# Retention, two windowed attention layers, causal attention and gated feed-forward layers

A Trainium2 kernel in raw Bass, and a series of changes to it. Each change is traced through the code, then its result is given.

The kernel runs two trips, each over two sequences of 512 rows held as eight groups of 128, through a retention layer, two window layers with GELU feed-forwards, a causal attention and a gated MLP. Every engine has its own instruction stream, and hand-placed semaphores order the streams; `link` makes the DVE wait for its own previous instruction. The activations stay in `xi` and `xM`, while each phase carves scratch buffers out of one `arena`. The PE takes PSUM banks through `take`, which rotates over seven banks, uses the eighth on request, and waits for the counts that release a bank's last contents. `phase_end` drains the engines and holds them until all have finished a phase.

## The inputs

The reference program's inputs, by name, type and shape:

~~~text
L0_attn_x: float32 [4, 512, 128]
L0_attn_Wq: float32 [128, 128]
L0_attn_bq: float32 [128]
L0_attn_Wk: float32 [128, 128]
L0_attn_bk: float32 [128]
L0_attn_Wv: float32 [128, 256]
L0_attn_bv: float32 [256]
L0_attn_Wg: float32 [128, 256]
L0_attn_bg: float32 [256]
L0_attn_Wo: float32 [256, 128]
L0_attn_bo: float32 [128]
L0_ffn_wqkv: float32 [2, 128, 1536]
L0_ffn_q_scale: float32 [2, 64]
L0_ffn_k_scale: float32 [2, 64]
L0_ffn_wo: float32 [2, 512, 128]
L0_ffn_ln_g: float32 [2, 128]
L0_ffn_ln_b: float32 [2, 128]
L0_ffn_w1: float32 [2, 128, 682]
L0_ffn_b1: float32 [2, 682]
L0_ffn_w2: float32 [2, 341, 128]
L0_ffn_b2: float32 [2, 128]
L1_attn_Wk: float32 [128, 128]
L1_attn_Wq: float32 [128, 128]
L1_attn_Wv: float32 [128, 128]
L1_attn_Wo: float32 [128, 128]
L1_attn_bo: float32 [128]
L1_attn_kln_g: float32 [8]
L1_attn_kln_b: float32 [8]
L1_attn_qln_g: float32 [8]
L1_attn_qln_b: float32 [8]
L1_ffn_w1_w: float32 [512, 128]
L1_ffn_w1_s: float32 [512]
L1_ffn_w2_w: float32 [512, 128]
L1_ffn_w2_s: float32 [512]
L1_ffn_h1_w: float32 [512, 512]
L1_ffn_h1_s: float32 [512]
L1_ffn_h2_w: float32 [512, 512]
L1_ffn_h2_s: float32 [512]
L1_ffn_w3_w: float32 [128, 512]
L1_ffn_w3_s: float32 [128]
~~~

## The kernel

This version passes the check below. Parts that the changes do not touch are left out, as marked.

~~~python
from contextlib import ExitStack
import concourse.bass as bass
from concourse import mybir
ALU = mybir.AluOpType
ACT = mybir.ActivationFunctionType
F32 = mybir.dt.float32
F32R = mybir.dt.float32r
BF16 = mybir.dt.bfloat16
AX = mybir.AxisListType.X
P = 128
S = 512
NT = 4
G = 8
D = 128
H1, K1, V1 = 16, 8, 16
H2, D2, WIN = 8, 64, 64
HID = 341
KB = [128, 128, 85]
H3, D3 = 16, 8
EPS = 1e-5
def offsets(parts):
    at, out = 0, {}
    for name, width in parts:
        out[name] = (at, width)
        at += width
    return out, at
WEIGHTS, WEIGHTS_WIDTH = offsets(
# ... lines 28 to 32 left out
WEIGHT_CUTS = [0, WEIGHTS["qkv2_0"][0], WEIGHTS["qkv2_1"][0], WEIGHTS["f1"][0], WEIGHTS_WIDTH]
ROWS, ROWS_WIDTH = offsets(
    [("bvg1", 512), ("bo1", D), ("b2_0", D), ("b2_1", D), ("bo3", D), ("s3", D),
     ("g3", 256), ("b3", 256), ("qs0", 256), ("qs1", 256)])
CONSTS, CONSTS_WIDTH = offsets(
# ... lines 38 to 40 left out
def build(nc, x, wts, rows, consts, out):
    with ExitStack() as ctx:
        def sb(name, shape, dt=F32):
            return ctx.enter_context(nc.sbuf_tensor(name, shape, dt))
        def sem(name):
            return ctx.enter_context(nc.semaphore(name))
        W = sb("weights", [P, WEIGHTS_WIDTH])
        R = sb("rowconsts", [P, ROWS_WIDTH])
        C = sb("consts_sb", [P, CONSTS_WIDTH])
# ... lines 50 to 66 left out
        ARENA = 19900
        arena = sb("arena", [P, ARENA])
        def carve(sizes):
            offs, end = offsets(sizes)
            assert end <= ARENA, end
            return {k: arena[:, a:a + w] for k, (a, w) in offs.items()}
        def w_(name):
            a, n = WEIGHTS[name]
            return W[:, a:a + n]
        def r_(name):
            a, n = ROWS[name]
            return R[:, a:a + n]
        def c_(name):
            a, n = CONSTS[name]
            return C[:, a:a + n]
        ident = c_("ident")
        VW = H1 * (V1 + 1)
# ... lines 84 to 105 left out
        VA = H2 * (D2 + 1)
# ... lines 107 to 126 left out
        NSLOT = 8
# ... lines 128 to 131 left out
        QS = a3["QS"].rearrange("p (g h r) -> p g h r", g=G, h=H3)
        KS = a3["KS"].rearrange("p (g h r) -> p g h r", g=G, h=H3)
# ... lines 134 to 150 left out
        psum = [ctx.enter_context(nc.psum_tensor(f"bank{i}", [P, 512], F32)) for i in range(8)]
# ... lines 152 to 157 left out
        cleared = []
        def counter(name):
            s = sem(name)
            cleared.append(s)
            return s
        phase_done = counter("phase_done")
        x_loaded = [counter(f"x_loaded{b}") for b in range(2)]
        stored = counter("stored")
        dve_step = counter("dve_step")
        pool_step = counter("pool_step")
        pe_xT, xT_ready = counter("pe_xT"), counter("xT_ready")
        var_ready, rstd_ready = counter("var_ready"), counter("rstd_ready")
        xM_ready = counter("xM_ready")
        (pe_qk1, qk1_scaled, qkT_ready, pe_vg, gate_pre, gate_ready, pe_kM, kM_ready, ones_ready, xb1_ready,
         qx_ready, pe_sc, PT1_ready, pe_o1, pe_kv, state_ready, on_ready, cen_ready, gvar_ready, grstd_ready,
         cg_ready, y_ready, pe_yT, yT_ready, pe_wo1, z1_ready) = (counter(n) for n in (
             "pe_qk1", "qk1_scaled", "qkT_ready", "pe_vg", "gate_pre", "gate_ready", "pe_kM", "kM_ready",
             "ones_ready", "xb1_ready", "qx_ready", "pe_sc", "PT1_ready", "pe_o1", "pe_kv", "state_ready",
             "on_ready", "cen_ready", "gvar_ready", "grstd_ready", "cg_ready", "y_ready", "pe_yT", "yT_ready",
             "pe_wo1", "z1_ready"))
        (pads_ready, pe_hT, hT_ready, pe_q, pe_k, pe_v, sq_ready, ss_ready, rn_ready, qn_ready, swapped_ready,
         rot_ready, pe_qT, pe_kT, qT_ready, kz_ready, vA_ready, pe_S, sm_ready, smx_ready, P_ready, pe_PT,
         PT2_ready, pe_O, o_ready, pe_oT, oT_ready, pe_wo2, xa_ready, pe_hs, hn_ready, pe_wg, pe_wa, gel_ready,
         hh_ready, xb2_ready, pe_w2, xf_ready) = (counter(n) for n in (
             "pads_ready", "pe_hT", "hT_ready", "pe_q", "pe_k", "pe_v", "sq_ready", "ss_ready", "rn_ready",
             "qn_ready", "swapped_ready", "rot_ready", "pe_qT", "pe_kT", "qT_ready", "kz_ready", "vA_ready",
             "pe_S", "sm_ready", "smx_ready", "P_ready", "pe_PT", "PT2_ready", "pe_O", "o_ready", "pe_oT",
             "oT_ready", "pe_wo2", "xa_ready", "pe_hs", "hn_ready", "pe_wg", "pe_wa", "gel_ready", "hh_ready",
             "xb2_ready", "pe_w2", "xf_ready"))
        vS_landed = [counter(f"vS_landed{i}") for i in range(4)]
        (strips_blank, pe_qkv3, cen3_ready, v3_ready, var3_ready, rs3_ready, strips_ready, pe_qS, pe_kS, qS_ready,
         kxa_ready, kxd_ready, pe_A, mx_ready, negmax_ready, pe_qS2, qS2_ready, pe_B, E_ready, pe_V, oS_ready,
         pe_oS, oN_ready, pe_oN, oNT_ready, pe_wo3, z3_ready) = (counter(n) for n in (
             "strips_blank", "pe_qkv3", "cen3_ready", "v3_ready", "var3_ready", "rs3_ready", "strips_ready",
             "pe_qS", "pe_kS", "qS_ready", "kxa_ready", "kxd_ready", "pe_A", "mx_ready", "negmax_ready",
             "pe_qS2", "qS2_ready", "pe_B", "E_ready", "pe_V", "oS_ready", "pe_oS", "oN_ready", "pe_oN",
             "oNT_ready", "pe_wo3", "z3_ready"))
        xb3_ready = counter("xb3_ready")
        (pe_f1, pe_f2, silu_ready, h0_ready, pe_h1, h1_ready, pe_h2, h2_ready, pe_w3, z4_scaled, out_ready) = (
            counter(n) for n in ("pe_f1", "pe_f2", "silu_ready", "h0_ready", "pe_h1", "h1_ready", "pe_h2",
                                 "h2_ready", "pe_w3", "z4_scaled", "out_ready"))
        place = {}
        last = [None] * 8
        turn = [0]
        def take(pe, key, until, bank=None):
            if bank is None:
                bank = turn[0] % 7
                turn[0] += 1
            for s, v in last[bank] or []:
                pe.wait_ge(s, v)
            last[bank] = until
            place[key] = bank
            return psum[bank]
        def held(key):
            return psum[place[key]]
        def hn_seen(n):
            l, g = divmod(n, G)
            return (2 + G) * l + 2 + g + 1
        def phase_end(eng, k):
            eng.drain().then_inc(phase_done, 1)
            eng.wait_ge(phase_done, 4 * k)
        def pair_end(eng, it):
            eng.drain().then_inc(arrived, 1)
            eng.wait_ge(go, it + 1)
            eng.sem_inc(settle)
        PASS_A = [(t, h, n, (t + 1) * P) for t, n in ((0, 4), (1, 2), (2, 1), (3, 1)) for h in range(0, 4, n)]
        PASS_B = [(t, h, n, (NT - t) * P) for t, n in ((0, 1), (1, 1), (2, 2), (3, 4)) for h in range(0, 4, n)]
        NA, NB = len(PASS_A), len(PASS_B)
# ... lines 226 to 232 left out
        def tile(t):
            return slice(1 + t * P, 1 + (t + 1) * P)
        block = ctx.enter_context(nc.Block())
        @block.tensor
        def _(pe):
            def transposes(bank, sources, n=None):
                for i, src in enumerate(sources):
                    mm = pe.transpose(bank[:, i * P:(i + 1) * P], src, ident)
                return mm
            def features(c, b, ready, count):
                bank = take(pe, ("xT", c), [(xT_ready, c + 1)])
                pe.wait_ge(ready, count)
                transposes(bank, [xM[:, 4 * b + t, :] for t in range(NT)]).then_inc(pe_xT, 1)
# ... lines 246 to 263 left out
                def scores(g):
                    b, t = divmod(g, NT)
                    pe.wait_ge(qx_ready, g + 1)
                    for c in range(4):
                        bank = take(pe, ("sc", g, c), [(PT1_ready, 4 * g + c + 1)])
                        pe.matmul(bank[:], kT1[:, b, t * P:(t + 1) * P], qx1[:, 4 * c:4 * c + 4, :],
                                  start=True, stop=True).then_inc(pe_sc, 1)
# ... lines 271 to 308 left out
            def window_layer(l):
                src = xM if l == 0 else xi
                for s in range(G + 3):
                    g = s - 1
                    if 0 <= g < G:
                        n = G * l + g
                        pe.wait_ge(rot_ready, n + 1)
                        bank = take(pe, ("qT", n), [(qT_ready, n + 1)])
                        transposes(bank, [qk2[:, g % 2, i * P:(i + 1) * P] for i in range(4)]).then_inc(pe_qT, 1)
                        bank = take(pe, ("kT", n), [(kz_ready, n + 1)])
                        transposes(bank, [qk2[:, g % 2, 512 + i * P:512 + (i + 1) * P] for i in range(4)])\
                            .then_inc(pe_kT, 1)
                    g = s
                    if g < G:
                        n = G * l + g
                        b, t = divmod(g, NT)
                        if t == 0:
                            i = 4 * l + b
                            bank = take(pe, ("hT", i), [(hT_ready, i + 1)])
                            if l == 0:
                                pe.wait_ge(xM_ready, NT * (b + 1))
                            else:
                                pe.wait_ge(xf_ready, NT * (b + 1))
# ... lines 332 to 391 left out
            def gelu_layer(l):
                for g in range(G):
                    n = G * l + g
                    pe.wait_ge(xa_ready, n + 1)
                    bank = take(pe, ("hs", n), [(hn_ready, n + 1)])
                    mm = pe.matmul(bank[:, 0:64], c_("shift"), xi[:, g, 64:P], start=True, stop=(g % NT == 0))
                    if g % NT:
                        mm = pe.matmul(bank[:, 0:64], c_("carry"), xi[:, g - 1, 64:P], start=False, stop=True)
                    mm.then_inc(pe_hs, 1)
                    if g >= 1:
                        normed(l, g - 1)
                normed(l, G - 1)
                for b in range(2):
                    pe.wait_ge(hT_ready, 4 * l + 2 + b + 1)
                    for kb, K in enumerate(KB):
                        i = 3 * (2 * l + b) + kb
                        for name, at, done, until in (("wg", HID, pe_wg, gel_ready), ("wa", 0, pe_wa, hh_ready)):
                            bank = take(pe, (name, i), [(until, i + 1)])
                            pe.matmul(bank[0:K, :], w_(f"w1_{l}")[:, at + kb * P:at + kb * P + K],
                                      hT[:, b, 1:S + 1], start=True, stop=True).then_inc(done, 1)
                for g in range(G):
                    n = G * l + g
                    b, t = divmod(g, NT)
                    if t == 0:
                        pe.wait_ge(hh_ready, 3 * (2 * l + b) + 3)
                    bank = take(pe, ("w2", n), [(xf_ready, n + 1)])
                    for kb, K in enumerate(KB):
                        mm = pe.matmul(bank[:, 0:P], hh2[0:K, b, kb, t * P:(t + 1) * P],
                                       w_(f"w2_{l}")[0:K, kb * P:(kb + 1) * P], start=(kb == 0), stop=(kb == 2))
                    mm.then_inc(pe_w2, 1)
            def normed(l, g):
                n = G * l + g
                b, t = divmod(g, NT)
                i = 4 * l + 2 + b
                if t == 0:
                    take(pe, ("hT", i), [(hT_ready, i + 1)], bank=7)
                pe.wait_ge(hn_ready, n + 1)
                mm = pe.transpose(held(("hT", i))[:, t * P:(t + 1) * P], hn2[:, g % 2, :], ident)
                mm.then_inc(pe_hT, 1)
            def causal():
# ... lines 432 to 439 left out
                def strips(u):
                    b, quad = divmod(u, 4)
                    pe.wait_ge(strips_ready, NT * (b + 1))
                    for name, src, done, until in (
                            ("qS", QS, pe_qS, [(qS_ready, u + 1)]),
                            ("kS", KS, pe_kS, [(kxd_ready, u + 1)])):
                        bank = take(pe, (name, u), until)
                        transposes(bank, [src[:, 4 * b + t, 4 * quad:4 * quad + 4, :].rearrange("p h r -> p (h r)")
                                          for t in range(NT)]).then_inc(done, 1)
# ... lines 449 to 461 left out
                def strips_shifted(u):
                    b, quad = divmod(u, 4)
                    pe.wait_ge(negmax_ready, u + 1)
                    bank = take(pe, ("qS2", u), [(qS2_ready, u + 1)])
                    transposes(bank, [QS[:, 4 * b + t, 4 * quad:4 * quad + 4, :].rearrange("p h r -> p (h r)")
                                      for t in range(NT)]).then_inc(pe_qS2, 1)
# ... lines 468 to 491 left out
                def head_outputs(u):
                    bank = take(pe, ("oS", u), [(oN_ready, u + 1)])
                    pe.wait_ge(oS_ready, u + 1)
                    transposes(bank, [oS3[:, t * P:(t + 1) * P] for t in range(NT)]).then_inc(pe_oS, 1)
                LAG = 3
# ... lines 497 to 570 left out
        def _(dve):
            steps = [0]
            def link(ins):
                steps[0] += 1
                ins.then_inc(dve_step, 1)
                dve.wait_ge(dve_step, steps[0])
            def norm_stats(k, parts):
                for i, part in enumerate(parts):
                    link(dve.bn_stats(stats[:, 6 * i:6 * i + 6], part))
                link(dve.bn_aggr(meanvar[:, k % 4, :], stats[:, 0:6 * len(parts)]))
                dve.tensor_scalar(vareps[:, k % 4:k % 4 + 1], meanvar[:, k % 4, 1:2], EPS, None, ALU.add)\
                    .then_inc(var_ready, 1)
            def norm_apply(k, dst, src):
                dve.wait_ge(rstd_ready, k + 1)
                return dve.tensor_scalar(dst, src, meanvar[:, k % 4, 0:1], rstd[:, k % 4:k % 4 + 1],
                                         ALU.subtract, ALU.mult)
            def retention():
                dve.memset(v1[:, :, :, V1:V1 + 1], 1.0).then_inc(ones_ready, 1)
                for b in range(2):
                    for kind in range(4):
# ... lines 591 to 594 left out
                        dve.scalar_tensor_tensor(out=scaled1[:, kind, :], in0=held(("qk1", i))[:],
                                                 scalar=w_("bqk1")[:, kind:kind + 1],
                                                 in1=c_("rot1")[:, kind * S:(kind + 1) * S],
                                                 op0=ALU.add, op1=ALU.mult).then_inc(qk1_scaled, 1)
                    for t in range(NT):
                        g = 4 * b + t
# ... lines 601 to 604 left out
                        dve.tensor_tensor(gate1[:, g, :], held(("vg", g))[:, 256:512], r_("bvg1")[:, 256:512],
                                          ALU.add).then_inc(gate_pre, 1)
                def expand(g):
                    b, t = divmod(g, NT)
# ... lines 609 to 624 left out
                def update_state(g):
# ... lines 626 to 631 left out
                    else:
                        link(dve.tensor_tensor(tmp, held(("kv", g))[:, 0:VW], c_("statemask"), ALU.mult))
                        dve.scalar_tensor_tensor(out=state[:, b, :], in0=state[:, b, :], scalar=c_("chunkdecay"),
                                                 in1=tmp, op0=ALU.mult, op1=ALU.add).then_inc(state_ready, 1)
                def normalise(g):
                    o = held(("o1", g))[:, 0:VW].rearrange("p (h d) -> p h d", h=H1)
# ... lines 638 to 645 left out
                    link(dve.reciprocal(den, den))
                    dve.tensor_tensor(on1[:], o[:, :, 0:V1], den.to_broadcast([P, H1, V1]), ALU.mult)\
                        .then_inc(on_ready, 1)
                    dve.wait_ge(on_ready, g + 1)
                    link(dve.tensor_reduce(a1["mu"], on1[:], AX, ALU.add))
                    link(dve.tensor_scalar(mu, mu, 1.0 / V1, None, ALU.mult))
                    if g >= 2:
                        dve.wait_ge(cg_ready, g - 1)
                    dve.tensor_tensor(cen1[:, g % 2], on1[:], mu.to_broadcast([P, H1, V1]), ALU.subtract)\
                        .then_inc(cen_ready, 1)
                    dve.wait_ge(cen_ready, g + 1)
                    link(dve.tensor_tensor(sq1[:], cen1[:, g % 2], cen1[:, g % 2], ALU.mult))
                    link(dve.tensor_reduce(a1["mu"], sq1[:], AX, ALU.add))
                    dve.tensor_scalar(gvar1[:, g % 2, :], a1["mu"], 1.0 / V1, EPS, ALU.mult, ALU.add)\
                        .then_inc(gvar_ready, 1)
                def gated(g):
                    dve.wait_ge(grstd_ready, g + 1)
                    dve.wait_ge(cg_ready, g + 1)
                    if g >= 2:
                        dve.wait_ge(pe_yT, g - 1)
                    dve.tensor_tensor(y1[:, g % 2, :].rearrange("p (h d) -> p h d", h=H1), cg1[:, g % 2],
                                      grstd1[:, g % 2, :].unsqueeze(2).to_broadcast([P, H1, V1]), ALU.mult)\
                        .then_inc(y_ready, 1)
                def residual(g):
                    dve.wait_ge(pe_wo1, g + 1)
                    dve.wait_ge(xb1_ready, 1)
                    if g >= 2:
                        dve.wait_ge(xM_ready, g - 1)
                    dve.tensor_tensor(z1[:, g % 2, :], held(("wo1", g))[:, 0:P], xi[:, g, :], ALU.add)\
                        .then_inc(z1_ready, 1)
                    dve.wait_ge(z1_ready, g + 1)
                    norm_stats(LN1 + g, [z1[:, g % 2, :]])
                expand(0)
                for s in range(G + 5):
                    if s < G:
                        masked(s)
                    if s + 1 < G:
                        expand(s + 1)
                    if 1 <= s <= G:
                        if (s - 1) % NT < NT - 1:
# ... lines 686 to 688 left out
                        gated(s - 2)
                    if 4 <= s:
                        if s - 4 < G:
                            residual(s - 4)
                        if s >= 5:
                            norm_apply(LN1 + s - 5, xM[:, s - 5, :], z1[:, (s - 5) % 2, :]).then_inc(xM_ready, 1)
            def window_layer(l):
                src = xM if l == 0 else xi
                for s in range(G + 3):
                    g = s
                    if g < G:
                        n = G * l + g
                        dve.wait_ge(sq_ready, 2 * n + 2)
                        link(dve.tensor_reduce(ss2[:, g % 2, :], sq2.rearrange("p (h d) -> p h d", d=D2),
                                               AX, ALU.add))
                        dve.tensor_scalar(ss2[:, g % 2, :], ss2[:, g % 2, :], 1e-24, None, ALU.max)\
                            .then_inc(ss_ready, 1)
                    g = s - 1
                    if 0 <= g < G:
                        n = G * l + g
                        if n >= 2:
                            dve.wait_ge(pe_PT, 2 * (n - 1))
                        band = c_("band_first" if g % NT == 0 else "band")
                        for c in range(2):
                            dve.wait_ge(pe_S, 2 * n + c + 1)
                            dve.tensor_tensor(sm2[:, g % 2, 4 * c:4 * c + 4, :],
                                              held(("S", n, c))[:].rearrange("p (h j) -> p h j", h=4),
                                              band.unsqueeze(1).to_broadcast([P, 4, P]), ALU.add)\
                                .then_inc(sm_ready, 1)
                        dve.wait_ge(sm_ready, 2 * n + 2)
                        link(dve.tensor_reduce(a2["mx"], sm2[:, g % 2], AX, ALU.max))
                        dve.tensor_tensor(sm2[:, g % 2], sm2[:, g % 2],
                                          a2["mx"].unsqueeze(2).to_broadcast([P, H2, P]), ALU.subtract)\
                            .then_inc(smx_ready, 1)
                    g = s
                    if g < G:
# ... lines 725 to 728 left out
                        dve.wait_ge(rn_ready, n + 1)
                        for i, name in enumerate("qk"):
                            dve.tensor_tensor(
                                qk2[:, g % 2, 512 * i:512 * i + 512].rearrange("p (h d) -> p h d", h=H2),
                                held((name, n))[:].rearrange("p (h d) -> p h d", h=H2),
                                rn2[:, g % 2, H2 * i:H2 * i + H2].unsqueeze(2).to_broadcast([P, H2, D2]),
                                ALU.mult).then_inc(qn_ready, 1)
                        dve.wait_ge(qn_ready, 2 * n + 2)
                        if n:
                            dve.wait_ge(rot_ready, n)
                        heads = qk2[:, g % 2, :].rearrange("p (i h d) -> p i h d", i=2, h=H2)
                        swap = swapped2.rearrange("p (i h d) -> p i h d", i=2, h=H2)
                        for half in range(2):
                            a, z = 32 * half, 32 * (1 - half)
                            dve.tensor_tensor(swap[:, :, :, a:a + 32], heads[:, :, :, z:z + 32],
                                              table2[:, l, 1, t, :, a:a + 32].unsqueeze(2)
                                              .to_broadcast([P, 2, H2, 32]), ALU.mult).then_inc(swapped_ready, 1)
                    g = s - 2
                    if 0 <= g < G:
# ... lines 748 to 750 left out
                        for c in range(2):
# ... lines 752 to 755 left out
                            dve.tensor_tensor(o2[:, g % 2, 4 * c:4 * c + 4, :], o[:, :, 0:D2],
                                              rs.to_broadcast([P, 4, D2]), ALU.mult).then_inc(o_ready, 1)
                    g = s - 3
                    if 0 <= g < G:
# ... lines 760 to 763 left out
            def gelu_layer(l):
                first = LN2 + G * l
                def apply(g):
                    n = G * l + g
                    if n >= 2:
                        dve.wait_ge(pe_hT, hn_seen(n - 2))
                    norm_apply(first + g, hn2[:, g % 2, 0:64], xi[:, g, 0:64])
                    norm_apply(first + g, hn2[:, g % 2, 64:P], held(("hs", n))[:, 0:64]).then_inc(hn_ready, 1)
                for g in range(G):
                    n = G * l + g
                    dve.wait_ge(xa_ready, n + 1)
                    dve.wait_ge(pe_hs, n + 1)
                    norm_stats(first + g, [xi[:, g, 0:64], held(("hs", n))[:, 0:64]])
                    if g >= 1:
                        apply(g - 1)
                apply(G - 1)
                for b in range(2):
                    for kb, K in enumerate(KB):
                        i = 3 * (2 * l + b) + kb
                        dve.wait_ge(gel_ready, i + 1)
                        dve.wait_ge(pe_wa, i + 1)
                        dve.scalar_tensor_tensor(out=hh2[0:K, b, kb, :], in0=held(("wa", i))[0:K, :],
                                                 scalar=w_(f"b1_{l}")[0:K, kb:kb + 1], in1=gel2[0:K, i % 2, :],
                                                 op0=ALU.add, op1=ALU.mult).then_inc(hh_ready, 1)
                last_norm = LN2 + 2 * G
                dve.wait_ge(xb2_ready, l + 1)
                for g in range(G):
                    n = G * l + g
                    dve.wait_ge(pe_w2, n + 1)
                    dve.tensor_tensor(xi[:, g, :], held(("w2", n))[:, 0:P], xi[:, g, :], ALU.add)\
                        .then_inc(xf_ready, 1)
                    if l == 1:
                        dve.wait_ge(xf_ready, n + 1)
                        norm_stats(last_norm + g, [xi[:, g, :]])
                        if g >= 1:
                            norm_apply(last_norm + g - 1, xM[:, g - 1, :], xi[:, g - 1, :]).then_inc(xM_ready, 1)
                if l == 1:
                    norm_apply(last_norm + G - 1, xM[:, G - 1, :], xi[:, G - 1, :]).then_inc(xM_ready, 1)
            def causal():
                def stats3(g):
# ... lines 804 to 807 left out
                    mu = a3["mu"]
                    link(dve.tensor_reduce(mu, bank, AX, ALU.add))
                    link(dve.tensor_scalar(mu, mu, 1.0 / D3, None, ALU.mult))
                    dve.tensor_tensor(cen3[:, g % 2], bank, mu.unsqueeze(2).to_broadcast([P, 32, D3]),
                                      ALU.subtract).then_inc(cen3_ready, 1)
                    dve.wait_ge(cen3_ready, g + 1)
                    link(dve.tensor_tensor(sq3[:], cen3[:, g % 2], cen3[:, g % 2], ALU.mult))
                    link(dve.tensor_reduce(mu, sq3[:], AX, ALU.add))
                    dve.tensor_scalar(var3[:, g % 2, :], mu, 1.0 / D3, EPS, ALU.mult, ALU.add)\
                        .then_inc(var3_ready, 1)
                def cut(g):
                    dve.wait_ge(rs3_ready, g + 1)
                    if g:
                        dve.wait_ge(strips_ready, g)
                    link(dve.tensor_tensor(n3[:], cen3[:, g % 2],
                                           rs3[:, g % 2, :].unsqueeze(2).to_broadcast([P, 32, D3]), ALU.mult))
                    link(dve.tensor_tensor(n3[:], n3[:], r_("g3").rearrange("p (h d) -> p h d", h=32), ALU.mult))
                    link(dve.tensor_tensor(n3[:], n3[:], r_("b3").rearrange("p (h d) -> p h d", h=32), ALU.add))
                    link(dve.tensor_copy(hi3[:], n3[:].rearrange("p h d -> p (h d)")))
                    hi = hi3[:].bitcast(F32).rearrange("p (h d) -> p h d", h=32)
                    if g == 0:
                        dve.wait_ge(strips_blank, 2)
                    dve.tensor_copy(QS[:, g, :, 0:8], hi[:, 0:16, :])
                    dve.tensor_copy(QS[:, g, :, 8:16], hi[:, 0:16, :])
                    dve.tensor_copy(KS[:, g, :, 0:8], hi[:, 16:32, :])
                    dve.tensor_copy(KS[:, g, :, 16:24], hi[:, 16:32, :])
                    dve.tensor_tensor(QS[:, g, :, 16:24], n3[:, 0:16, :], hi[:, 0:16, :], ALU.subtract)
                    dve.tensor_tensor(KS[:, g, :, 8:16], n3[:, 16:32, :], hi[:, 16:32, :], ALU.subtract)\
                        .then_inc(strips_ready, 1)
                for g in range(G + 1):
                    if g < G:
# ... lines 839 to 841 left out
                def kstrips(u):
                    dve.wait_ge(kxa_ready, u + 1)
                    if u >= 2:
                        dve.wait_ge(pe_B, NB * (u - 1))
                    for h in (2, 3):
                        ins = dve.tensor_copy(kx[32 * h:32 * h + 32, u % 2, h, :],
                                              held(("kS", u))[32 * h:32 * h + 32, :])
                    ins.then_inc(kxd_ready, 1)
                def maxima(u):
                    b, quad = divmod(u, 4)
                    for j, (t, h, n, wide) in enumerate(PASS_A):
                        i = NA * u + j
                        dve.wait_ge(pe_A, i + 1)
                        dve.tensor_reduce(mx3[:, u % 2, t, h:h + n],
                                          held(("A", i))[:, 0:n * wide].rearrange("p (h j) -> p h j", h=n),
                                          AX, ALU.max).then_inc(mx_ready, 1)
                    dve.wait_ge(mx_ready, NA * (u + 1))
                    mx = mx3[:, u % 2]
                    if u:
                        dve.wait_ge(negmax_ready, u)
                    neg = neg3[:].bitcast(F32).rearrange("p (t h) -> p t h", t=NT)
                    link(dve.tensor_scalar(neg3[:].rearrange("p (t h) -> p t h", t=NT), mx, -1.0, None, ALU.mult))
                    dst = QS[:, 4 * b:4 * b + 4, 4 * quad:4 * quad + 4, :]
                    dve.tensor_copy(dst[:, :, :, 24], neg)
                    dve.scalar_tensor_tensor(out=dst[:, :, :, 25], in0=mx, scalar=-1.0, in1=neg,
                                             op0=ALU.mult, op1=ALU.subtract).then_inc(negmax_ready, 1)
                def weighted(u):
                    b, quad = divmod(u, 4)
                    dve.wait_ge(pe_oS, u + 1)
                    o = held(("oS", u))[:].rearrange("p (t h r) -> p t h r", t=NT, h=4)
                    link(dve.reciprocal(r3[:], o[:, :, :, D3]))
                    dve.tensor_tensor(oN3[:, 4 * b:4 * b + 4, 4 * quad:4 * quad + 4, :], o[:, :, :, 0:D3],
                                      r3[:].unsqueeze(3).to_broadcast([P, NT, 4, D3]), ALU.mult)\
                        .then_inc(oN_ready, 1)
                for s in range(G + 2):
                    if s < G:
                        kstrips(s)
                    if s >= 2:
                        weighted(s - 2)
                    if s < G:
                        maxima(s)
                for g in range(G):
                    dve.wait_ge(pe_wo3, g + 1)
                    dve.wait_ge(xb3_ready, 1)
                    if g >= 2:
                        dve.wait_ge(xM_ready, 2 * G + g - 1)
                    dve.tensor_tensor(z3[:, g % 2, :], held(("wo3", g))[:, 0:P], xi[:, g, :], ALU.add)\
                        .then_inc(z3_ready, 1)
                    dve.wait_ge(z3_ready, g + 1)
                    norm_stats(LN3 + g, [z3[:, g % 2, :]])
                    if g >= 1:
                        norm_apply(LN3 + g - 1, xM[:, g - 1, :], z3[:, (g - 1) % 2, :]).then_inc(xM_ready, 1)
                norm_apply(LN3 + G - 1, xM[:, G - 1, :], z3[:, (G - 1) % 2, :]).then_inc(xM_ready, 1)
            def mlp():
                for i in range(2 * 4):
                    b, k = divmod(i, 4)
                    dve.wait_ge(silu_ready, i + 1)
                    dve.wait_ge(pe_f2, i + 1)
                    dve.scalar_tensor_tensor(out=h04[:, b, k, :], in0=held(("f2", i))[:],
                                             scalar=w_("s4")[:, 4 + k:5 + k], in1=silu4[:, i % 2, :],
                                             op0=ALU.mult, op1=ALU.mult).then_inc(h0_ready, 1)
                for g in range(G):
                    dve.wait_ge(pe_w3, g + 1)
                    dve.tensor_tensor(t4[:, g % 2, :], held(("w3", g))[:, 0:P], r_("s3"), ALU.mult)\
                        .then_inc(z4_scaled, 1)
                    dve.wait_ge(z4_scaled, g + 1)
                    if g >= 2:
                        dve.wait_ge(out_ready, g - 1)
                    link(dve.tensor_tensor(z4[:, g % 2, :], t4[:, g % 2, :], xM[:, g, :], ALU.add))
                    norm_stats(LN4 + g, [z4[:, g % 2, :]])
                    if g >= 1:
                        norm_apply(LN4 + g - 1, xi[:, g - 1, :], z4[:, (g - 1) % 2, :]).then_inc(out_ready, 1)
                norm_apply(LN4 + G - 1, xi[:, G - 1, :], z4[:, (G - 1) % 2, :]).then_inc(out_ready, 1)
            dve.memset(neghalf[:], -0.5)
            dve.memset(hT[64:P, :, 0:1], 0.0)
            dve.wait_ge(consts_loaded, 16)
            dve.tensor_copy(mask_ij[:], c_("mask_ij"))
            dve.tensor_copy(mask_ji[:], c_("mask_ji"))
            dve.tensor_copy(ident_bf[:], ident)
            for s in loaded:
                dve.wait_ge(s, 16)
            rot2 = c_("rot2").rearrange("p (k t d) -> p k t d", k=4, t=NT)
            for l in range(2):
                gains = r_(f"qs{l}").rearrange("p (k d) -> p k d", k=4)
                for k in range(4):
                    dve.tensor_tensor(table2[:, l, k % 2, :, k // 2, :], rot2[:, k, :, :],
                                      gains[:, k:k + 1, :].to_broadcast([P, NT, D2]), ALU.mult)
            for name in ("g3", "b3"):
                ins = dve.tensor_scalar(r_(name), r_(name), float(D) ** -0.25, None, ALU.mult)
# ... lines 931 to 945 left out
            def evac(dst, src):
                return act.activation(dst, src, ACT.Copy)
            def features(c, b):
                act.wait_ge(pe_xT, c + 1)
                evac(hT[:, b, 1:S + 1], held(("xT", c))[:]).then_inc(xT_ready, 1)
# ... lines 951 to 1028 left out
            def gelu_layer(l):
                for b in range(2):
                    i = 4 * l + 2 + b
                    act.wait_ge(pe_hT, (2 + G) * l + 2 + NT * (b + 1))
                    act.activation(hT[:, b, 1:S + 1], held(("hT", i))[:], ACT.Identity,
                                   bias=w_(f"ln2_{l}")[:, 1:2], scale=w_(f"ln2_{l}")[:, 0:1]).then_inc(hT_ready, 1)
                for b in range(2):
                    for kb, K in enumerate(KB):
                        i = 3 * (2 * l + b) + kb
                        act.wait_ge(pe_wg, i + 1)
                        if i >= 2:
                            act.wait_ge(hh_ready, i - 1)
                        act.activation(gel2[0:K, i % 2, :], held(("wg", i))[0:K, :], ACT.Gelu,
                                       bias=w_(f"b1_{l}")[0:K, 3 + kb:4 + kb], scale=1.0).then_inc(gel_ready, 1)
# ... lines 1043 to 1112 left out
        def _(pool):
            def root(k):
                pool.wait_ge(var_ready, k + 1)
                pool.tensor_tensor(rstd[:, k % 4:k % 4 + 1], vareps[:, k % 4:k % 4 + 1], neghalf[:], ALU.pow)\
                    .then_inc(rstd_ready, 1)
            def retention():
                for b in range(2):
                    pool.wait_ge(x_loaded[b], 16)
                pool.tensor_tensor(xi[:], xM[:], r_("bo1").unsqueeze(1).to_broadcast([P, G, D]), ALU.add)\
                    .then_inc(xb1_ready, 1)
                for b in range(2):
                    for side, dst in ((0, qT1), (1, kT1)):
                        pool.wait_ge(qk1_scaled, 4 * b + 2 * side + 2)
                        pool.tensor_tensor(dst[:, b, :], scaled1[:, 2 * side, :], scaled1[:, 2 * side + 1, :],
                                           ALU.add).then_inc(qkT_ready, 1)
                for s in range(G + 4):
                    g = s
                    if g < G:
# ... lines 1131 to 1137 left out
                        pool.wait_ge(gvar_ready, g + 1)
                        pool.tensor_tensor(grstd1[:, g % 2, :], gvar1[:, g % 2, :],
                                           neghalf[:].to_broadcast([P, H1]), ALU.pow).then_inc(grstd_ready, 1)
                    if s >= 3 and s - 3 < G:
                        root(LN1 + s - 3)
            def window_layer(l):
                for g in range(G):
                    n = G * l + g
                    t = g % NT
                    pool.wait_ge(ss_ready, n + 1)
                    pool.tensor_tensor(rn2[:, g % 2, :], ss2[:, g % 2, :], neghalf[:].to_broadcast([P, 16]), ALU.pow)\
                        .then_inc(rn_ready, 1)
                    pool.wait_ge(qn_ready, 2 * n + 2)
                    heads = qk2[:, g % 2, :].rearrange("p (i h d) -> p i h d", i=2, h=H2)
                    pool.tensor_tensor(straight2.rearrange("p (i h d) -> p i h d", i=2, h=H2), heads,
                                       table2[:, l, 0, t, :, :].unsqueeze(2).to_broadcast([P, 2, H2, D2]), ALU.mult)\
                        .then_inc(pool_step, 1)
                    pool.wait_ge(pool_step, n + 1)
                    pool.wait_ge(swapped_ready, 2 * n + 2)
                    pool.tensor_tensor(qk2[:, g % 2, :], straight2, swapped2, ALU.add).then_inc(rot_ready, 1)
            def gelu_layer(l):
                for g in range(G):
                    root(LN2 + G * l + g)
                pool.wait_ge(pe_hs, G * (l + 1))
                pool.wait_ge(hn_ready, G * (l + 1))
                ins = pool.tensor_tensor(xi[:], xi[:], r_(f"b2_{l}").unsqueeze(1).to_broadcast([P, G, D]), ALU.add)
                if l == 0:
                    ins.then_inc(xb2_ready, 1)
                else:
                    ins.then_inc(pool_step, 1)
                    pool.wait_ge(pool_step, 2 * G + 1)
                    pool.tensor_tensor(xi[:], xi[:], xM[:], ALU.add).then_inc(xb2_ready, 1)
                    for g in range(G):
                        root(LN2 + 2 * G + g)
            def causal():
                pool.memset(QS[:, :, :, 24:32], 0.0)
                pool.memset(KS[:, :, :, 24:26], 1.0)
                pool.memset(KS[:, :, :, 26:32], 0.0)
                pool.memset(vp[:, :, :, D3:D3 + 1], 1.0)
                pool.memset(vp[:, :, :, D3 + 1:32], 0.0)
                pool.drain().then_inc(strips_blank, 2)
                for g in range(G):
                    pool.wait_ge(var3_ready, g + 1)
                    pool.tensor_tensor(rs3[:, g % 2, :], var3[:, g % 2, :], neghalf[:].to_broadcast([P, 32]), ALU.pow)\
                        .then_inc(rs3_ready, 1)
                pool.tensor_tensor(xi[:], xM[:], r_("bo3").unsqueeze(1).to_broadcast([P, G, D]), ALU.add)\
                    .then_inc(xb3_ready, 1)
                for g in range(G):
                    root(LN3 + g)
            pool.memset(kx[:].bitcast(F32), 0.0)
            pool.wait_ge(tables_ready, 1)
            pool.drain().then_inc(tables_ready, 1)
            with pool.Fori(0, 2) as it:
                retention()
                phase_end(pool, 1)
                pool.memset(kz[:], 0.0)
                pool.memset(vS2[:], 0.0)
                pool.drain().then_inc(settle, 1)
                pool.memset(vS2[:, :, :, D2:D2 + 1], 1.0)
                pool.memset(vA2[:, :, :, D2:D2 + 1], 1.0)
                pool.drain().then_inc(pads_ready, 1)
                for l in range(2):
# ... lines 1200 to 1208 left out
        def _(sp):
            sp.dma_start(C[:], consts).then_inc(consts_loaded, 16)
            sp.dma_start(R[:], rows.to_broadcast([P, ROWS_WIDTH])).then_inc(loaded[0], 16)
            for i in range(1, 4):
                a, z = (0 if i == 1 else WEIGHT_CUTS[i]), WEIGHT_CUTS[i + 1]
                sp.dma_start(W[:, a:z], wts[:, a:z]).then_inc(loaded[i], 16)
            with sp.Fori(0, 2) as it:
# ... lines 1216 to 1231 left out
                for g in range(G):
                    b, t = divmod(g, NT)
                    sp.wait_ge(out_ready, g + 1)
                    sp.dma_start(out[2 * it + b].rearrange("(t p) d -> p t d", p=P)[:, t, :], xi[:, g, :])\
                        .then_inc(stored, 16)
# ... lines 1237 to 1242 left out
def _layout(inp):
    import numpy as np
    f = {k: np.asarray(v) for k, v in inp.items()}
    def swap(a):
        return a.reshape(a.shape[:-1] + (-1, 2))[..., ::-1].reshape(a.shape)
    def blocks(a):
        return a.reshape(-1, P, a.shape[-1]).transpose(1, 0, 2).reshape(P, -1)
    def padded(a):
        n = -(-a.shape[0] // P) * P
        return np.concatenate([a, np.zeros((n - a.shape[0],) + a.shape[1:], a.dtype)])
    def cols(*vs):
        return np.stack(vs, axis=1)
# ... lines 1255 to 1273 left out
    def halves(a):
        return np.concatenate([a[32:], a[:32]])
    r = {"bvg1": np.concatenate([f["L0_attn_bv"], f["L0_attn_bg"]]), "bo1": f["L0_attn_bo"],
         "b2_0": f["L0_ffn_b2"][0], "b2_1": f["L0_ffn_b2"][1], "bo3": f["L1_attn_bo"], "s3": f["L1_ffn_w3_s"],
         "g3": np.concatenate([np.tile(f["L1_attn_qln_g"], H3), np.tile(f["L1_attn_kln_g"], H3)]),
         "b3": np.concatenate([np.tile(f["L1_attn_qln_b"], H3), np.tile(f["L1_attn_kln_b"], H3)])}
# ... lines 1280 to 1325 left out
def kernel(**inputs):
# ... lines 1327 to 1330 left out
    args = [nc.dram_tensor(f"{n}_dram", a.shape, F32, kind="ExternalInput").ap() for n, a in arrays.items()]
    out = nc.dram_tensor("out_dram", arrays["x"].shape, F32, kind="ExternalOutput").ap()
# ... lines 1333 to 1336 left out
~~~

## The check

Each version is built for the chip and then run in the instruction-level simulator with its race detector on. The run must end, and the outputs must be finite and agree with the reference within bounds. A version can fail by a data race (a PSUM bank conflict among them), a semaphore race, a deadlock, NaN or inf, wrong values, a read of memory that it has not written, or a refusal by the build. The simulator fills memory that was never written with NaN and refuses most reads of bytes that still belong to an earlier tile.

## Change 1, to the kernel above

~~~diff
--- before.py
+++ after.py
@@ -698,11 +698,25 @@
                     g = s
                     if g < G:
                         n = G * l + g
+                        t = g % NT
                         dve.wait_ge(sq_ready, 2 * n + 2)
                         link(dve.tensor_reduce(ss2[:, g % 2, :], sq2.rearrange("p (h d) -> p h d", d=D2),
                                                AX, ALU.add))
                         dve.tensor_scalar(ss2[:, g % 2, :], ss2[:, g % 2, :], 1e-24, None, ALU.max)\
                             .then_inc(ss_ready, 1)
+                        if n:
+                            dve.wait_ge(qn_ready, n)
+                        for i, name in enumerate("qk"):
+                            raw = held((name, n))[:].rearrange("p (h d) -> p h d", h=H2)
+                            plain = straight2[:, 512 * i:512 * i + 512].rearrange("p (h d) -> p h d", h=H2)
+                            swap = swapped2[:, 512 * i:512 * i + 512].rearrange("p (h d) -> p h d", h=H2)
+                            dve.tensor_tensor(plain, raw, table2[:, l, 0, t, i:i + 1, :].to_broadcast([P, H2, D2]),
+                                              ALU.mult)
+                            dve.tensor_tensor(swap[:, :, 0:32], raw[:, :, 32:64],
+                                              table2[:, l, 1, t, i:i + 1, 0:32].to_broadcast([P, H2, 32]), ALU.mult)
+                            dve.tensor_tensor(swap[:, :, 32:64], raw[:, :, 0:32],
+                                              table2[:, l, 1, t, i:i + 1, 32:64].to_broadcast([P, H2, 32]),
+                                              ALU.mult).then_inc(swapped_ready, 1)
                     g = s - 1
                     if 0 <= g < G:
                         n = G * l + g
~~~

The DVE's window_layer now also multiplies the unnormalised q and k banks by table2 into straight2 and swapped2, behind a wait on qn_ready, with two more increments of swapped_ready per group. Two things are to be checked: whether Pool's swapped_ready count of 2 * n + 2 stands for the swapped2 values it adds, and whether straight2 and swapped2 are rewritten only after Pool's reads for the previous group.

In `window_layer` each group now raises `swapped_ready` four times: once per name in the new block, and once per `half` in the older loop, which writes the swapped normalised heads into `swapped2`. In group 0 the new block gives counts 1 and 2, and the `half` loop gives 3 and 4. Pool's add waits for `pool.wait_ge(swapped_ready, 2 * n + 2)`, which is 2. Ahead of that Pool waits for `qn_ready` at 2, which the DVE raises with its writes of `qk2`, after the new block and before the `half` loop. Both waits are met while the `half` loop's writes are still to come, so Pool reads all 1024 columns of `swapped2` unordered against them. That is a data race.

Group 1's new block opens with `dve.wait_ge(qn_ready, n)`, at 1, and the DVE's own group 0 has already raised that count to 2. Pool's reads end with `rot_ready`, whose wait stands further down. So this wait does not order the rewriting of `straight2` and `swapped2` behind those reads. The wait on `sq_ready` may still do so, since the PE's part for group 1 follows its own wait for `rot_ready` at 1. The race above is met in group 0 either way.

Verdict: it fails with a data race.

Result: the version failed with a data race.

~~~text
RaceCondition: Single-core race (core 0)
READ(arena) without proper synchronization with prior op WRITE(arena) which is DVE instruction #237, but this READ is only synchronized with DVE instructions through #236.
Prior Instruction I-3791 : DVE TensorTensor wait:S[qn_ready]>=2 out=[dt.float32@arena_set+7168:[[19900, 128], [64, 16], [1, 32]]] in=[dt.float32@arena_set+4128:[[19900, 128], [64, 16], [1, 32]], dt.float32@rotary2_set+512:[[2048, 128], [64, 2], [0, 8], [1, 32]]] op=AluOpType.mult  update:S[swapped_ready]++1
Current Instruction I-6561 :  PL TensorTensor wait:S[swapped_ready]>=2 out=[dt.float32@arena_set+4096:[[19900, 128], [1, 1024]]] in=[dt.float32@arena_set+6144:[[19900, 128], [1, 1024]], dt.float32@arena_set+7168:[[19900, 128], [1, 1024]]] op=AluOpType.add  update:S[rot_ready]++1
~~~

## Change 2, to the kernel above

~~~diff
--- before.py
+++ after.py
@@ -192,7 +192,6 @@
              "pe_qS", "pe_kS", "qS_ready", "kxa_ready", "kxd_ready", "pe_A", "mx_ready", "negmax_ready",
              "pe_qS2", "qS2_ready", "pe_B", "E_ready", "pe_V", "oS_ready", "pe_oS", "oN_ready", "pe_oN",
              "oNT_ready", "pe_wo3", "z3_ready"))
-        xb3_ready = counter("xb3_ready")
         (pe_f1, pe_f2, silu_ready, h0_ready, pe_h1, h1_ready, pe_h2, h2_ready, pe_w3, z4_scaled, out_ready) = (
             counter(n) for n in ("pe_f1", "pe_f2", "silu_ready", "h0_ready", "pe_h1", "h1_ready", "pe_h2",
                                  "h2_ready", "pe_w3", "z4_scaled", "out_ready"))
@@ -817,8 +816,6 @@
                         .then_inc(var3_ready, 1)
                 def cut(g):
                     dve.wait_ge(rs3_ready, g + 1)
-                    if g:
-                        dve.wait_ge(strips_ready, g)
                     link(dve.tensor_tensor(n3[:], cen3[:, g % 2],
                                            rs3[:, g % 2, :].unsqueeze(2).to_broadcast([P, 32, D3]), ALU.mult))
                     link(dve.tensor_tensor(n3[:], n3[:], r_("g3").rearrange("p (h d) -> p h d", h=32), ALU.mult))
@@ -857,8 +854,6 @@
                                           AX, ALU.max).then_inc(mx_ready, 1)
                     dve.wait_ge(mx_ready, NA * (u + 1))
                     mx = mx3[:, u % 2]
-                    if u:
-                        dve.wait_ge(negmax_ready, u)
                     neg = neg3[:].bitcast(F32).rearrange("p (t h) -> p t h", t=NT)
                     link(dve.tensor_scalar(neg3[:].rearrange("p (t h) -> p t h", t=NT), mx, -1.0, None, ALU.mult))
                     dst = QS[:, 4 * b:4 * b + 4, 4 * quad:4 * quad + 4, :]
@@ -876,13 +871,11 @@
                 for s in range(G + 2):
                     if s < G:
                         kstrips(s)
+                        maxima(s)
                     if s >= 2:
                         weighted(s - 2)
-                    if s < G:
-                        maxima(s)
                 for g in range(G):
                     dve.wait_ge(pe_wo3, g + 1)
-                    dve.wait_ge(xb3_ready, 1)
                     if g >= 2:
                         dve.wait_ge(xM_ready, 2 * G + g - 1)
                     dve.tensor_tensor(z3[:, g % 2, :], held(("wo3", g))[:, 0:P], xi[:, g, :], ALU.add)\
@@ -1181,7 +1174,7 @@
                     pool.tensor_tensor(rs3[:, g % 2, :], var3[:, g % 2, :], neghalf[:].to_broadcast([P, 32]), ALU.pow)\
                         .then_inc(rs3_ready, 1)
                 pool.tensor_tensor(xi[:], xM[:], r_("bo3").unsqueeze(1).to_broadcast([P, G, D]), ALU.add)\
-                    .then_inc(xb3_ready, 1)
+                    .then_inc(pool_step, 1)
                 for g in range(G):
                     root(LN3 + g)
             pool.memset(kx[:].bitcast(F32), 0.0)
~~~

The change deletes xb3_ready and its wait, drops DVE waits on strips_ready and negmax_ready, makes Pool's xi addition increment pool_step, and calls maxima(s) before weighted(s - 2). Two things are to be checked: whether the pe_A counts maxima(s) awaits can arrive before weighted(s - 2) raises oN_ready, and whether Pool's write of xi is ordered before the DVE's z3 addition reads it.

`maxima(s)` waits for `pe_A` up to `NA * (s + 1)`, with NA = 1 + 2 + 4 + 4 = 11, and `weighted(s - 2)` raises `oN_ready`. Both stand in a DVE loop behind all eight cuts. Pool's addition into `xi` now raises `pool_step`, while the z3 addition for g = 0 keeps only a wait on `pe_wo3`, which counts matmuls. That second fault also lies behind the cuts.

`cut(g)` fills `n3` through links, the last link being the copy into `hi3`. Four unlinked copies and two unlinked subtractions that read `n3` follow. The loop has G + 1 trips and its `if g < G:` part comes first, so trip 8 has no statistics left and cut(7) directly follows cut(6). Its `rs3_ready` wait, at 8, reaches back through Pool to `var3_ready` 8 from stats3(7), ahead of cut(6).

So cut(7) overwrites `n3` ordered only behind cut(6)'s copy into `hi3`, not behind the subtraction reading `n3[:, 0:16, :]`: a data race. The Trainium skill's page "VectorE: DVE Perf Modes" measures stale data for a read after a write, not for this order.

Verdict: it fails with a data race.

Result: the version failed with a data race.

~~~text
RaceCondition: Single-core race (core 0)
WRITE(arena) without proper synchronization with prior op READ(arena) which is DVE instruction #739, but this WRITE is only synchronized with DVE instructions through #734.
Prior Instruction I-4847 : DVE TensorTensor out=[dt.float32@arena_set+7184:[[19900, 128], [32, 16], [1, 8]]] in=[dt.float32@arena_set+18432:[[19900, 128], [1, 128]], dt.float32@hi3_set:[[256, 128], [1, 128]]] op=AluOpType.subtract 
Current Instruction I-4850 : DVE TensorTensor wait:S[rs3_ready]>=8 out=[dt.float32@arena_set+18432:[[19900, 128], [1, 256]]] in=[dt.float32@arena_set+18176:[[19900, 128], [1, 256]], dt.float32@arena_set+19328:[[19900, 128], [1, 32], [0, 8]]] op=AluOpType.mult  update:S[dve_step]++1
~~~

## Change 3, to the kernel above

~~~diff
--- before.py
+++ after.py
@@ -1147,14 +1147,8 @@
                     pool.wait_ge(ss_ready, n + 1)
                     pool.tensor_tensor(rn2[:, g % 2, :], ss2[:, g % 2, :], neghalf[:].to_broadcast([P, 16]), ALU.pow)\
                         .then_inc(rn_ready, 1)
-                    pool.wait_ge(qn_ready, 2 * n + 2)
-                    heads = qk2[:, g % 2, :].rearrange("p (i h d) -> p i h d", i=2, h=H2)
-                    pool.tensor_tensor(straight2.rearrange("p (i h d) -> p i h d", i=2, h=H2), heads,
-                                       table2[:, l, 0, t, :, :].unsqueeze(2).to_broadcast([P, 2, H2, D2]), ALU.mult)\
-                        .then_inc(pool_step, 1)
-                    pool.wait_ge(pool_step, n + 1)
                     pool.wait_ge(swapped_ready, 2 * n + 2)
-                    pool.tensor_tensor(qk2[:, g % 2, :], straight2, swapped2, ALU.add).then_inc(rot_ready, 1)
+                    pool.tensor_tensor(straight2, straight2, swapped2, ALU.add).then_inc(rot_ready, 1)
             def gelu_layer(l):
                 for g in range(G):
                     root(LN2 + G * l + g)
@@ -1165,7 +1159,7 @@
                     ins.then_inc(xb2_ready, 1)
                 else:
                     ins.then_inc(pool_step, 1)
-                    pool.wait_ge(pool_step, 2 * G + 1)
+                    pool.wait_ge(pool_step, 1)
                     pool.tensor_tensor(xi[:], xi[:], xM[:], ALU.add).then_inc(xb2_ready, 1)
                     for g in range(G):
                         root(LN2 + 2 * G + g)
~~~

Pool's window_layer loses its multiplication by table2 and its waits on qn_ready and pool_step, writes the sum with swapped2 into straight2 instead of qk2, and gelu_layer waits for pool_step at 1. Two things are to be checked: whether straight2 holds group n's straight product when Pool adds swapped2, and whether the qk2 columns the PE transposes after rot_ready hold the rotated heads.

The line that formed group n's straight product was Pool's `tensor_tensor` of `heads` with `table2[:, l, 0, t, :, :]`, and the diff deletes it. What stays is `pool.tensor_tensor(straight2, straight2, swapped2, ALU.add)`, which reads its own output buffer. Group n's add therefore puts `swapped2` on top of older contents, and within a layer each later group adds to the previous sum. The order itself holds: the DVE waits for `rot_ready` at n before refilling `swapped2`, and `pool_step` now reaches exactly the 1 that `gelu_layer` awaits.

After `rot_ready` the PE transposes `qk2[:, g % 2, i * P:(i + 1) * P]` for q, and the columns from 512 for k. The DVE wrote those columns as the banks times `rn2`, the normalised heads. The add that used to overwrite them with the rotated heads now goes to `straight2`, which these transposes do not read. Queries and keys thus enter the scores without rotation and without the `qs0` and `qs1` gains, which reach them only through `table2`. Both window layers compute other attention weights, and the outputs carry wrong values.

Verdict: it gives wrong values.

Result: the version gave wrong values.

~~~text
output 0 (4, 512, 128): relative error 4.843e-01 (under 2e-2 is asked for); farthest at (2, 5, 18): 1.8042491674423218 for -3.1372289657592773
~~~

## Change 4, to the kernel above

~~~diff
--- before.py
+++ after.py
@@ -905,8 +905,6 @@
                     dve.tensor_tensor(t4[:, g % 2, :], held(("w3", g))[:, 0:P], r_("s3"), ALU.mult)\
                         .then_inc(z4_scaled, 1)
                     dve.wait_ge(z4_scaled, g + 1)
-                    if g >= 2:
-                        dve.wait_ge(out_ready, g - 1)
                     link(dve.tensor_tensor(z4[:, g % 2, :], t4[:, g % 2, :], xM[:, g, :], ALU.add))
                     norm_stats(LN4 + g, [z4[:, g % 2, :]])
                     if g >= 1:
~~~

The change removes from mlp the DVE's wait on out_ready that stood, from the third group on, before the write of z4. Two things are to be checked: whether norm_apply for group g - 2 has finished reading its half of z4 before group g overwrites it, and whether each meanvar and rstd slot is kept until the norm_apply that uses it has read it.

Group g writes `z4[:, g % 2, :]`, and the last reader of that half is `norm_apply(LN4 + g - 2, ...)`, which the DVE issues at the end of group g - 1. Group g then starts with the multiplication into `t4`, which raises `z4_scaled`, and `dve.wait_ge(z4_scaled, g + 1)` holds the write of `z4` until it has finished. There is one increment per group, so g + 1 is this group's own. The Trainium skill's page "PSUM — Partial Sum Buffer" states that VectorE queues are strict FIFO and that an engine-attached increment fires on completion. The multiplication stands behind `norm_apply` in that queue, so its increment covers the read of `z4`.

The slots of `meanvar`, `vareps` and `rstd` go by `k % 4`. `norm_apply` for k follows `norm_stats` for k + 1, and slot k is next written by `norm_stats` for k + 4, with the links of k + 2 and k + 3 between. Pool's `root(k + 4)` waits for `var_ready` at k + 5, raised behind that same `norm_apply`; Pool's read of `vareps` precedes the `rstd_ready` that `norm_apply` awaited. Every slot outlives its reader.

Verdict: it passes the check.

Result: the version passed the check.
